# Class-conditioned attention, then conditioned gated FFN with low-rank adapters, split fp16

A Trainium2 kernel in raw Bass, and a series of changes to it. Each change is traced through the code, then its result is given.

The kernel runs two phases over groups of four batches held in `xr`, a ring of `RING` group slots in SBUF. Phase A computes attention two batches (one pair) at a time and adds the Wo product back into the ring; phase B reloads batches in an order sorted by class and applies the class-conditioned layer, the gate, the FFN and a low-rank term. Most matmul operands are split into a high and a low fp16 half: the scalar engine writes the high half, the vector engine the low half, and the tensor engine forms three products in PSUM. The sync engine loads and stores with DMAs, and the vector engine, the tensor engine and gpsimd together sort the class ids. Each engine runs its own program, with the first and last trips peeled off the loops, and only counted semaphores order one engine against another.

## The inputs

The reference program's inputs, by name, type and shape:

~~~text
x: float32 [128, 64, 1024]
itok_B_0_15: int32 [128]
L0_cond_weights: float32 [16, 64, 64]
L0_attn_Wqkv: float32 [1024, 768]
L0_attn_bqkv: float32 [768]
L0_attn_Wo: float32 [256, 1024]
L0_attn_bo: float32 [1024]
L0_cond2_weight: float32 [16, 1024, 1024]
L0_ffn_W: float32 [1024, 1024]
L0_ffn_b: float32 [1024]
L0_ffn_A: float32 [64, 1024]
L0_ffn_B: float32 [1024, 64]
L0_ffn_gate_w: float32 [4, 1024]
L0_ffn_gate_b: float32 [4]
~~~

## The kernel

This version passes the check below. Parts that the changes do not touch are left out, as marked.

~~~python
from contextlib import ExitStack
import concourse.bass as bass
from concourse import mybir
F32, F16, I32 = mybir.dt.float32, mybir.dt.float16, mybir.dt.int32
ALU = mybir.AluOpType
ACT = mybir.ActivationFunctionType
AX = mybir.AxisListType
P = 128
S = 64
T = 1024
K = T // P
DH = 256
NC = 16
R = 64
RANKS = (8, 16, 32, 64)
G4 = len(RANKS)
RG = R + G4
BT = K * S
PT2 = 2 * BT
GR = 2 * PT2
RING = 4
PART = 2
STAGE = 2
UNIT = PART * T
TS = 4
PIECES = ((0, T), (T, T + T // 2), (T + T // 2, 2 * T))
NPC = len(PIECES)
SX = 16.0
SZ = 4.0
SC = 16.0
SW = 256.0
SP = 256.0
SU = 32.0
SO = SZ * SU
SQ = SZ * SC
EXP_SCALE = 1.0 / (SQ * SQ * DH ** 0.5)
MASKED = -1.0e30
B_QK, B_V, B_O, B_F, NBIAS = 0, 4, 6, 14, 22
def wait(eng, sem, i, a, b):
    if isinstance(i, int):
        if a * i + b > 0:
            eng.wait_ge(sem, a * i + b)
    else:
        assert a + b > 0, "the first looped step would wait for nothing: peel it"
        eng.wait_ge(sem, a * i + b)
def build(nc, NB, x_in, ids_in, wc_in, wqkv_in, wo_in, w2_in, w_in, ag_in, bl_in, bias_in, gb_in, out, x1, ws):
    NP = NB // 2
    GA = NP // 2
    IA = GA // 2
    NSL, GB, IB = NP, GA, IA
    assert GA % RING == 0 and NB <= P
    HALF, NLOAD = NB // 2, NC + 1
    UNITS_A, UNITS = NC * TS, NC * TS + K // PART
    assert UNITS_A == NP
    FA = 8 * GA
    ctx = ExitStack()
    with ctx:
        def sb(name, shape, dt):
            return ctx.enter_context(nc.sbuf_tensor(name, shape, dt))
        def sem(name):
            return ctx.enter_context(nc.semaphore(name))
# ... lines 62 to 70 left out
        NQ = 3 * DH
# ... lines 72 to 129 left out
        def carve(rows_, n):
            taken[0] += n
            assert taken[0] <= 2 * K * P
            return scratch[0:rows_, taken[0] - n:taken[0]]
# ... lines 134 to 153 left out
        E_, CNT, ONE, UPTO, USED = (per_c[:, n:n + 1] for n in range(5))
        START = [per_c[:, 5 + n:6 + n] for n in range(2)]
        VALID = [per_c[:, 7 + n:8 + n] for n in range(2)]
        KEY = [per_c[:, 9 + n:10 + n] for n in range(2)]
        AT = [per_c[:, 11 + n:12 + n] for n in range(2)]
        late = sb("late", [1, 2], F32)
        order = sb("order", [1, NB + NSL + 3 * NLOAD + 2], I32)
        SRC, NEED, COND, STREAM, AFTER = 0, NB, NB + NSL, NB + NSL + NLOAD, NB + NSL + 2 * NLOAD
        BEGIN = AFTER + NLOAD
        S_OWN, S_SLOT, S_COUNT, S_UPTO, S_KEYS, S_ROWKEYS, S_SEGMENTS = 3, 10, 11, 12, 23, 24, 40
        bank = [ctx.enter_context(nc.psum_tensor(f"bank{n}", [P, 512], F32)) for n in range(8)]
        zps = [[bank[0], bank[1]], [bank[2], bank[3]]]
        qkps, chps, wops = bank[4], bank[5], [bank[6], bank[7]]
        c2ps, fps, gps, trps = bank[0:4], [bank[4], bank[5]], bank[6], bank[7]
        mtps = trps[:, 0:P].bitcast(F16)
        s_ids, s_bias, s_gb = sem("ids_loaded"), sem("biases_loaded"), sem("gate_bias_loaded")
        s_x_first = sem("x_of_pair_0_loaded")
        s_unit = [sem(f"weight_unit_{n}_loaded") for n in ("even", "odd")]
        s_wuh, s_wul = sem("unit_piece_hi"), sem("unit_piece_lo")
        s_us = [sem(f"weight_unit_{n}_stored") for n in ("even", "odd")]
        s_pt = [sem(f"condition_part{t}_loaded") for t in range(TS)]
        s_wh, s_wl = sem("weight_hi_made"), sem("weight_lo_made")
# ... lines 176 to 207 left out
                c = slice(n, n + T // 2)
                at = k * T + n
                chunks.append((wo_in[:, at:at + T // 2], early[:, K * NQ + at:K * NQ + at + T // 2],
                               wo_h[:, k, c], wo_l[:, k, c]))
        chunks.append((ag_in.rearrange("p (k n) -> p k n", k=K), late_f[:, 0:K * RG].rearrange("p (k n) -> p k n", k=K),
                       ag[:, :, 0:RG], ag[:, :, RG:2 * RG]))
        chunks.append((bl_in, late_f[:, T:2 * T], bl_h[:, :], bl_l[:, :]))
        NCH = len(chunks)
        s_chunk = [sem(f"chunk{n}_loaded") for n in range(NCH)]
        def unit_halves(q, final):
            if final is not None:
                return [wf[:, h * K * T + final * UNIT:h * K * T + (final + 1) * UNIT] for h in range(2)]
            return [split_w[:, q % 2, h, :] for h in range(2)]
        def group_cols(g, lo=0, n=GR):
            return xr[:, bass.ds((g % RING) * GR + lo, n)]
        def batch_view(i, q, b):
            v = group_cols(2 * i + q // 2, (q % 2) * PT2 + b * BT, BT)
            return v.rearrange("p (k s) -> p k s", k=K)
        def split_view(q, b, half):
            return xs[:, q % 2, :, half * P + b * S:half * P + (b + 1) * S]
        def chunk_view(g, m):
            return group_cols(g).rearrange("p (b k s) -> p b k s", b=4, k=K)[:, :, m, :]
        def group_before(i, u):
            if u == 1:
                return i, 0
            return None if isinstance(i, int) and i == 0 else (i - 1, 1)
        def out_share(q, n, last):
            if last and q >= 2:
                return [] if q == 2 else [2 * n, 2 * n + 1]
            return [4 * (q % 2) + n]
        def x_ready(eng, i, q, phase_b):
            u = (q // 2) % 2
            n = q // 4
            if phase_b and isinstance(i, int) and i == 0 and q < 2:
                eng.wait_ge(s_slots, 64)
            elif phase_b:
                wait(eng, s_x[u], i, 64, 16 * IA + 64 * (n + u))
            elif isinstance(i, int) and i == 0 and q == 0:
                eng.wait_ge(s_x_first, 16)
            else:
                wait(eng, s_x[u], i, 16, 16 * (n + 1))
        block = ctx.enter_context(nc.Block())
        @block.sync
        def _(sp):
            def load_x(i, u):
                sp.dma_start(group_cols(2 * i + u), x_in[bass.ds(2 * i + u, 1), :, :].rearrange("a p n -> (a p) n")
                             ).then_inc(s_x[u], 16)
            def load_mix(i, q):
                n = q % 4
                wait(sp, s_wcl, i, 4, q - 3)
                sp.sem_inc(s_turn_sp, 1)
                for b in range(2):
                    e = sp.value_load(idr_i[0:1, bass.ds(8 * i + 2 * q + b, 1)], min_val=0, max_val=NC - 1)
                    dst = wcf[b * S:(b + 1) * S, n, :].rearrange("p (t d) -> p t d", t=2)[:, :, b * S:(b + 1) * S]
                    src = wc_in[bass.ds(e, 1), :, :, :].rearrange("a c t d -> (a c) t d")
                    sp.dma_start(dst, src).then_inc(s_wc[n], 16)
            def load_chunk(n):
                src, dst, _, _ = chunks[n]
                sp.dma_start(dst, src).then_inc(s_chunk[n], 16)
            def store_x1(i, u):
                wait(sp, s_res, i, 16, 8 * (u + 1))
                sp.sem_inc(s_turn_sp, 1)
                sp.dma_start(x1[bass.ds(4 * (2 * i + u), 4), :, :].rearrange("b p n -> p b n"),
                             group_cols(2 * i + u).rearrange("p (b n) -> p b n", b=4)).then_inc(s_st[u], 16)
            def load_unit(i, q):
                if isinstance(i, int) and 4 * i + q >= UNITS_A:
# ... lines 274 to 278 left out
            def store_unit(i, q):
                dst = ws[bass.ds(i, 1), :, q, :, :].rearrange("a p h n -> (a p) h n")
                sp.dma_start(dst, split_w[:, q % 2, :, :]).then_inc(s_us[q % 2], 16)
            def unit_turn(i, q, load=True):
                wait(sp, s_wul, i, 4 * NPC, NPC * (q - 1))
                sp.sem_inc(s_turn_sp, 1)
# ... lines 285 to 288 left out
                if load:
                    load_unit(i, q)
            def batches(i, u):
                return [sp.value_load(order[0:1, bass.ds(SRC + 4 * (2 * i + u) + b, 1)], min_val=0, max_val=NB - 1)
                        for b in range(4)]
            sp.dma_start(idr_i[:, :], ids_in.to_broadcast([P, NB])).then_inc(s_ids, 16)
            sp.dma_start(idc_i[0:NB, :], ids_in.rearrange("a b -> b a")).then_inc(s_ids, 16)
            sp.dma_start(group_cols(0, 0, PT2), x_in[0, :, 0:PT2]).then_inc(s_x_first, 16)
            for n in range(2):
                load_chunk(n)
            sp.dma_start(bias[:, :], bias_in).then_inc(s_bias, 16)
            for n in range(2, 5):
                load_chunk(n)
            sp.dma_start(group_cols(0, PT2, PT2), x_in[0, :, PT2:GR]).then_inc(s_x[0], 16)
            sp.wait_ge(s_ids, 32)
            sp.wait_ge(s_zero, 1)
            load_chunk(5)
            load_mix(0, 0)
            for n in range(6, K):
                load_chunk(n)
            load_mix(0, 1)
            for n in range(2):
                sp.sem_inc(s_us[n], 16)
            load_unit(0, 0)
            load_x(0, 1)
            load_unit(0, 1)
            for n in range(K, NCH):
                load_chunk(n)
            for h in range(2):
                sp.dma_start(gb[:, h, :], gb_in.to_broadcast([P, G4])).then_inc(s_gb, 16)
            def body(i, first=False, last=False):
                for u in range(2):
                    if not last:
                        wait(sp, s_st[u], i, 16, 0)
                        sp.sem_inc(s_turn_sp, 1)
                        wait(sp, s_x[u], i, 16, 16)
                        sp.sem_inc(s_turn_sp, 1)
                        load_x(i + 1, u)
# ... lines 327 to 349 left out
            for h in range(2):
                sp.wait_ge(s_res, FA - 4 + 4 * h)
                n = slice(h * BT // 2, (h + 1) * BT // 2)
                sp.dma_start(x1[NB - 4:NB, :, n].rearrange("b p n -> p b n"), last_g[:, :, n]).then_inc(s_last, 16)
            def load_slots(i, u, rs):
                for b, r in enumerate(rs):
                    sp.dma_start(group_cols(2 * i + u, b * BT, BT),
                                 x1[bass.ds(r, 1), :, :].rearrange("a p n -> (a p) n")).then_inc(s_x[u], 16)
            def store_out(i, u):
                rs = batches(i, u)
                wait(sp, s_res, i, 16, FA + 8 * (u + 1))
                sp.sem_inc(s_turn_sp, 1)
                for b, r in enumerate(rs):
                    sp.dma_start(out[bass.ds(r, 1), :, :].rearrange("a p n -> (a p) n"),
                                 group_cols(2 * i + u, b * BT, BT)).then_inc(s_out[u], 16)
            sp.wait_ge(s_st[1], 16 * (IA - 1))
            sp.wait_ge(s_st[0], 16 * IA)
            sp.wait_ge(s_last, 33)
            load_slots(0, 1, seconds)
            for q in range(2, 4):
                sp.wait_ge(s_wul, NPC * (UNITS_A + q - 1))
                load_unit(IA, q)
            def body_b(i, first=False, last=False):
                for u in range(2):
                    if not last:
                        rs = batches(i + 1, u)
                        wait(sp, s_out[u], i, 64, 0)
                        sp.sem_inc(s_turn_sp, 1)
                        wait(sp, s_x[u], i, 64, 16 * IA + 64 * u)
                        sp.sem_inc(s_turn_sp, 1)
                        load_slots(i + 1, u, rs)
                    if u == 1:
                        store_out(i, 0)
                    elif not first:
                        store_out(i - 1, 1)
            body_b(0, first=True)
            with sp.Fori(1, IB - 1) as i:
                body_b(i)
            body_b(IB - 1, last=True)
            store_out(IB - 1, 1)
            for u in range(2):
                sp.wait_ge(s_out[u], 64 * IB)
        @block.gpsimd
        def _(pool):
            pool.memset(ident[:, :], 0.0).then_inc(s_pm0, 1)
            pool.memset(ones[:, :], 1.0).then_inc(s_pm0, 1)
            pool.memset(ONE, 1.0).then_inc(s_pm0, 1)
            pool.iota(cols[:, 0:1], pattern=[[0, 1]], base=0, channel_multiplier=1,
                      allow_small_or_imprecise_dtypes=True).then_inc(s_cst, 1)
            pool.iota(iota_e[:, :], pattern=[[1, NC]], base=0, channel_multiplier=0,
                      allow_small_or_imprecise_dtypes=True).then_inc(s_cst, 1)
            pool.iota(iota_s[:, :], pattern=[[1, NB]], base=0, channel_multiplier=0,
                      allow_small_or_imprecise_dtypes=True).then_inc(s_cst, 1)
            pool.iota(E_, pattern=[[0, 1]], base=0, channel_multiplier=1,
                      allow_small_or_imprecise_dtypes=True).then_inc(s_cst, 1)
            pool.wait_ge(s_pm0, 3)
            pool.affine_select(out=lower[:, :], in_=ones[:, 0:NB], compare_op=ALU.is_gt, fill=0.0, base=0,
# ... lines 407 to 419 left out
            def link(ins):
                done[0] += 1
                ins.then_inc(s_sort, 1)
                pool.wait_ge(s_sort, done[0])
            def find_segments():
                pool.wait_ge(s_sort, S_UPTO)
                link(pool.tensor_tensor(START[0], UPTO, CNT, ALU.subtract))
                link(pool.tensor_scalar(USED, CNT, 1.0, None, ALU.min))
# ... lines 428 to 436 left out
            def order_segments():
                pool.wait_ge(s_sort, S_ROWKEYS)
                done[0] = S_ROWKEYS
                for u in range(2):
# ... lines 441 to 449 left out
            def write_order():
                pool.wait_ge(s_sort, S_SEGMENTS + 1)
                done[0] = S_SEGMENTS + 1
                n = NB + 4 * NLOAD
# ... lines 454 to 472 left out
            PACE = 8
# ... lines 474 to 490 left out
            def first_slots():
# ... lines 492 to 501 left out
                for b, r in enumerate(rs):
                    pool.dma_start(group_cols(0, b * BT, BT),
                                   x1[bass.ds(r, 1), :, :].rearrange("a p n -> (a p) n")).then_inc(s_slots, 16)
            pool.wait_ge(s_wl, K + 4)
            pool.wait_ge(s_order, 1)
            load_condition(0)
# ... lines 508 to 513 left out
        def _(act):
            Copy, Iden = ACT.Copy, ACT.Identity
            def x_hi(i, q, phase_b=False):
                x_ready(act, i, q, phase_b)
                for b in range(2):
                    last = nc.scalar.activation(split_view(q, b, 0), batch_view(i, q, b), Copy, scale=SX)
                last.then_inc(s_xh, 1)
            def mix_hi(i, q):
                wait(act, s_wc[q % 4], i, 32, 32 * (q // 4 + 1))
                wait(act, s_u, i, 4, q - 1)
                nc.scalar.activation(wch[:, q % 2, :], wcf[:, q % 4, :], Copy, scale=SC).then_inc(s_wch, 1)
            def chunk_hi(n):
                _, src, hi, _ = chunks[n]
                act.wait_ge(s_chunk[n], 16)
                nc.scalar.activation(hi, src, Copy, scale=SW).then_inc(s_wh, 1)
            x_hi(0, 0)
            for n in range(K):
                chunk_hi(n)
                if n == 5:
                    mix_hi(0, 0)
                if n == 6:
                    x_hi(0, 1)
            def unit_hi(i, q, pieces, final=None):
                for c in pieces:
                    if c == 0:
                        wait(act, s_unit[q % 2], i, 32, 16 * (q // 2) + 16)
                        if final is None:
                            wait(act, s_us[q % 2], i, 32, 16 * (q // 2))
                    lo, hi = PIECES[c]
                    nc.scalar.activation(unit_halves(q, final)[0][:, lo:hi], stage[:, q % 2, lo:hi], Copy,
                                         scale=SW).then_inc(s_wuh, 1)
            def out_chunks(i, u, ms, phase_b=False):
                n0 = FA if phase_b else 0
                b0 = B_F if phase_b else B_O
                for m in ms:
# ... lines 549 to 551 left out
                    ring = chunk_view(2 * i + u, m)
                    nc.scalar.activation(ring, ring, Iden, bias=bias[:, b0 + m:b0 + m + 1]).then_inc(s_ft, 1)
            def z_hi(i, q):
                wait(act, s_z, i, 4, q + 1)
                for h in range(2):
                    e = nc.scalar.activation(zh[:, q % 2, h * 384:(h + 1) * 384], zps[q % 2][h][:, 0:384], Copy,
                                             scale=SZ / (SX * SW))
                e.then_inc(s_zh, 1)
            def a_step(i, q, last=False):
                u, j = q // 2, q % 2
                before = group_before(i, u)
                def oo(n):
                    if before:
                        out_chunks(*before, out_share(q, n, last))
                    elif n % 2 == 1:
                        chunk_hi(K + 2 * q + n // 2)
                end = last and q == 3
                if end:
                    oo(0)
                else:
                    unit_hi(i, q, (0, 1))
                wait(act, s_qk, i, 4, q + 1)
                for c in range(4):
                    e = nc.scalar.activation(qkh[:, c, :], qkps[:, c * P:(c + 1) * P], Iden, bias=biasq[:, c:c + 1])
                e.then_inc(s_qkh, 1)
                if not end:
                    mix_hi(i, q + 1)
                unit_hi(i, q, (0,) if end else (2,))
                oo(1 if end else 0)
                wait(act, s_sm, i, 4, q + 1)
                nc.scalar.activation(ex[:, :], sm[:, :], ACT.Exp, bias=soft[:, 0:1], scale=-1.0,
                                     accum_out=soft[:, 1:2]).then_inc(s_e, 1)
                if not (last and q >= 2):
                    x_hi(i, q + 2)
                oo(2 if end else 1)
                wait(act, s_t, i, 4, q + 1)
                nc.scalar.copy(pth[:, :], chps[:, 0:P]).then_inc(s_pth, 1)
                if end:
                    unit_hi(i, q, (1,))
                oo(3 if end else 2)
                wait(act, s_u, i, 4, q + 1)
                nc.scalar.activation(uh[:, :], chps[:, 0:P], Copy, scale=SU / (SC * SP)).then_inc(s_uh, 1)
                if end:
                    unit_hi(i, q, (2,))
                else:
                    z_hi(i, q + 1)
                    oo(3)
                wait(act, s_o, i, 4, q + 1)
                for c in range(2):
                    e = nc.scalar.activation(oh[:, u, c, j * P:(j + 1) * P], chps[:, c * P:(c + 1) * P], Iden,
                                             bias=biasq[:, 4 + c:5 + c])
                e.then_inc(s_oh, 1)
            def a_body(i, last=False):
                for q in range(4):
                    a_step(i, q, last)
            act.sem_inc(s_last, 1)
            act.wait_ge(s_bias, 16)
            nc.scalar.activation(biasq[:, 0:4], bias[:, B_QK:B_QK + 4], Copy, scale=SQ).then_inc(s_bq, 1)
            nc.scalar.activation(biasq[:, 4:6], bias[:, B_V:B_V + 2], Copy, scale=SO).then_inc(s_bq, 1)
            act.wait_ge(s_bq, 2)
            z_hi(0, 0)
# ... lines 613 to 617 left out
            def y_set(i, q, t):
                wait(act, s_c2, i, 16, 4 * q + t + 1 + TS)
                wait(act, s_yf, i, 16, 4 * q + t - 1)
                src = c2ps[t][:, :].rearrange("p (m h n) -> p m h n", m=2, h=2)
                nc.scalar.activation(tt[:, t % 2, :, :], src[:, :, 1, :], Copy, scale=1.0 / SW).then_inc(s_tt, 1)
                wait(act, s_yf, i, 16, 4 * q + t + 1)
                nc.scalar.copy(yh[:, q // 2, 2 * t:2 * t + 2, (q % 2) * P:(q % 2 + 1) * P], yf[:, t % 2, :, :]
                               ).then_inc(s_yh, 1)
            def gate_copy(i, q):
                wait(act, s_g, i, 4, q + 1)
                wait(act, s_gs, i, 4, q)
                nc.scalar.copy(gt[:, :], gps[:, RG:2 * RG]).then_inc(s_gt, 1)
            def gate_exp(i, u):
                wait(act, s_dd, i, 2, u + 1)
                nc.scalar.activation(ee[:, :, :], dd[:, :, :], ACT.Exp).then_inc(s_ee, 1)
            def middle_copy(i, u):
                wait(act, s_mt, i, 2, u + 1)
                nc.scalar.copy(mT[:, :], mtps).then_inc(s_mT, 1)
            def b_step(i, q, first=False, last=False):
# ... lines 637 to 646 left out
                if first and q == 0:
                    for n in range(2):
                        act.wait_ge(s_us[n], 16 + 16 * UNITS_A // 2)
                y_set(i, q, 1)
                if not (last and q == 3):
                    x_hi(i, q + 1, phase_b=True)
                if first and q == 0:
                    chunk_hi(K + 4)
                    chunk_hi(K + 5)
                y_set(i, q, 2)
                y_set(i, q, 3)
                if first and q < 2:
                    for n in range(2 * q, 2 * q + 2):
                        unit_hi(IA, n, range(NPC), n)
                if j == 0 and before:
                    middle_copy(pi, pu)
                if before:
                    out_chunks(pi, pu, range(4 * j, 4 * j + 4), phase_b=True)
            def b_body(i, first=False, last=False):
                for q in range(4):
                    b_step(i, q, first, last)
            x_hi(0, 0, phase_b=True)
# ... lines 669 to 677 left out
        def _(dve):
# ... lines 679 to 684 left out
            def link(ins):
                done[0] += 1
                ins.then_inc(s_sort, 1)
                dve.wait_ge(s_sort, done[0])
            def dve_copy(n, dst, src):
                dve.wait_ge(s_sp, n)
                return v.tensor_copy(dst, src)
# ... lines 692 to 707 left out
            def unit_lo(i, q, pieces, final=None):
                for c in pieces:
                    wait(dve, s_wuh, i, 4 * NPC, NPC * q + c + 1)
                    lo, hi = PIECES[c]
                    high, low = unit_halves(q, final)
                    v.scalar_tensor_tensor(out=low[:, lo:hi], in0=stage[:, q % 2, lo:hi], scalar=SW,
                                           in1=high[:, lo:hi], op0=ALU.mult, op1=ALU.subtract).then_inc(s_wul, 1)
            def x_lo(i, q, b, phase_b=False):
                x_ready(dve, i, q, phase_b)
                wait(dve, s_xh, i, 4, (NP if phase_b else 0) + q + 1)
                e = v.scalar_tensor_tensor(out=split_view(q, b, 1), in0=batch_view(i, q, b), scalar=SX,
                                           in1=split_view(q, b, 0), op0=ALU.mult, op1=ALU.subtract)
                if b == 1:
                    e.then_inc(s_xl, 1)
            def mix_lo(i, q):
                wait(dve, s_wch, i, 4, q + 1)
                v.scalar_tensor_tensor(out=wcl[:, q % 2, :], in0=wcf[:, q % 4, :], scalar=SC, in1=wch[:, q % 2, :],
                                       op0=ALU.mult, op1=ALU.subtract).then_inc(s_wcl, 1)
            def chunk_lo(n):
                _, src, hi, lo = chunks[n]
                dve.wait_ge(s_wh, n + 1)
                v.scalar_tensor_tensor(out=lo, in0=src, scalar=SW, in1=hi, op0=ALU.mult,
                                       op1=ALU.subtract).then_inc(s_wl, 1)
            link(dve_copy(1, CNT, trps[0:NC, 0:1]))
            for b in range(2):
                x_lo(0, 0, b)
            for n in range(K):
                chunk_lo(n)
                if n == 0:
                    link(dve_copy(2, UPTO, trps[0:NC, 0:1]))
                if n == 5:
                    mix_lo(0, 0)
                if n == 6:
                    for b in range(2):
                        x_lo(0, 1, b)
            def residual(i, u, ms, phase_b=False):
                n0 = FA if phase_b else 0
                for m in ms:
                    wait(dve, s_ft, i, 16, n0 + 8 * u + m + 1)
                    wait(dve, s_f, i, 16, n0 + 8 * u + m + 1)
                    ring = chunk_view(2 * i + u, m)
                    if phase_b:
                        cross = fps[m % 2][:, 2 * P:4 * P].rearrange("p (b s) -> p b s", b=4)
                        v.scalar_tensor_tensor(out=ring, in0=cross, scalar=1.0 / (SX * SW), in1=ring,
                                               op0=ALU.mult, op1=ALU.add).then_inc(s_fs, 1)
                        wait(dve, s_fs, i, 16, 8 * u + m + 1)
                    src, scale = (fps, 1.0 / (SX * SW)) if phase_b else (wops, 1.0 / (SO * SW))
                    v.scalar_tensor_tensor(out=ring, in0=src[m % 2][:, 0:2 * P].rearrange("p (b s) -> p b s", b=4),
                                           scalar=scale, in1=ring, op0=ALU.mult, op1=ALU.add).then_inc(s_res, 1)
            def z_lo(i, q):
                wait(dve, s_zh, i, 4, q + 1)
# ... lines 759 to 764 left out
            def a_step(i, q, last=False):
                u, j = q // 2, q % 2
                before = group_before(i, u)
                def oo(n):
                    if before:
                        residual(*before, out_share(q, n, last))
                    elif n % 2 == 1:
                        chunk_lo(K + 2 * q + n // 2)
                end = last and q == 3
                if end:
                    oo(0)
                else:
                    unit_lo(i, q, (0, 1))
                wait(dve, s_qkh, i, 4, q + 1)
                for c in range(4):
                    e = v.scalar_tensor_tensor(out=qkl[:, c, :], in0=qkps[:, c * P:(c + 1) * P],
                                               scalar=biasq[:, c:c + 1], in1=qkh[:, c, :], op0=ALU.add,
                                               op1=ALU.subtract)
                e.then_inc(s_qkl, 1)
                if end:
                    unit_lo(i, q, (0,))
                else:
                    mix_lo(i, q + 1)
                oo(1 if end else 0)
                wait(dve, s_s, i, 4, q + 1)
                dve.sem_inc(s_turn_dve, 1)
                v.tensor_tensor_reduce(out=sm[:, :], in0=chps[:, 0:P], in1=mask[:, :], scale=-EXP_SCALE,
                                       scalar=3.0e38, op0=ALU.add, op1=ALU.min,
                                       accum_out=soft[:, 0:1]).then_inc(s_sm, 1)
                wait(dve, s_e, i, 4, q + 1)
                v.reciprocal(soft[:, 2:3], soft[:, 1:2]).then_inc(s_r, 1)
                wait(dve, s_r, i, 4, q + 1)
                v.tensor_scalar(pn[:, :], ex[:, :], soft[:, 2:3], SP, ALU.mult, ALU.mult).then_inc(s_p, 1)
                if not end:
                    unit_lo(i, q, (2,))
                if not (last and q >= 2):
                    x_lo(i, q + 2, 0)
                oo(2 if end else 1)
                wait(dve, s_pth, i, 4, q + 1)
                v.tensor_tensor(ptl[:, :], chps[:, 0:P], pth[:, :], ALU.subtract).then_inc(s_ptl, 1)
                if not (last and q >= 2):
                    x_lo(i, q + 2, 1)
                if end:
                    unit_lo(i, q, (1,))
                oo(3 if end else 2)
                wait(dve, s_uh, i, 4, q + 1)
                v.scalar_tensor_tensor(out=ul[:, :], in0=chps[:, 0:P], scalar=SU / (SC * SP), in1=uh[:, :],
                                       op0=ALU.mult, op1=ALU.subtract).then_inc(s_ul, 1)
                if end:
                    unit_lo(i, q, (2,))
                else:
                    z_lo(i, q + 1)
                    oo(3)
                wait(dve, s_oh, i, 4, q + 1)
                for c in range(2):
                    e = v.scalar_tensor_tensor(out=ol[:, u, c, j * P:(j + 1) * P], in0=chps[:, c * P:(c + 1) * P],
                                               scalar=biasq[:, 4 + c:5 + c], in1=oh[:, u, c, j * P:(j + 1) * P],
                                               op0=ALU.add, op1=ALU.subtract)
                e.then_inc(s_ol, 1)
            def a_body(i, last=False):
                for q in range(4):
                    a_step(i, q, last)
            z_lo(0, 0)
            dve_copy(3, row_keys[:, :], trps[0:NC, 0:2 * NC]).then_inc(s_sort, 1)
            a_step(0, 0)
            dve_copy(4, rows[:, :], trps[0:1, 0:NB + 4 * NLOAD + NSL]).then_inc(s_sort, 1)
            for q in range(1, 4):
                a_step(0, q)
# ... lines 833 to 837 left out
            def y_set(i, q, t):
                wait(dve, s_yl, i, 16, 4 * q + t - 1)
                wait(dve, s_tt, i, 16, 4 * q + t + 1)
                src = c2ps[t][:, :].rearrange("p (m h n) -> p m h n", m=2, h=2)
                v.scalar_tensor_tensor(out=yf[:, t % 2, :, :], in0=src[:, :, 0, :], scalar=1.0 / SW, in1=tt[:, t % 2, :, :],
                                       op0=ALU.mult, op1=ALU.add).then_inc(s_yf, 1)
                wait(dve, s_yh, i, 16, 4 * q + t + 1)
                c = slice((q % 2) * P, (q % 2 + 1) * P)
                v.tensor_tensor(yl[:, q // 2, 2 * t:2 * t + 2, c], yf[:, t % 2, :, :], yh[:, q // 2, 2 * t:2 * t + 2, c],
                                ALU.subtract).then_inc(s_yl, 1)
            def gate_sum(i, q):
                wait(dve, s_gt, i, 4, q + 1)
                v.tensor_tensor(gs[:, q % 2, :], gps[:, 0:RG], gt[:, :], ALU.add).then_inc(s_gs, 1)
            STEPS = 12
            def gating(i, u, part):
                n = [0 if part == 1 else 5]
                def link(ins):
                    n[0] += 1
                    ins.then_inc(s_chain, 1)
                    wait(dve, s_chain, i, 2 * STEPS, u * STEPS + n[0])
# ... lines 858 to 893 left out
            def b_step(i, q, first=False, last=False):
# ... lines 895 to 901 left out
                    gate_sum(i - 1, 3)
                if j == 0 and before:
                    gating(pi, pu, 1)
                y_set(i, q, 1)
                if j == 0 and before:
                    gating(pi, pu, 2)
                if not (last and q == 3):
                    for b in range(2):
                        x_lo(i, q + 1, b, phase_b=True)
                if first and q == 0:
                    chunk_lo(K + 4)
                    chunk_lo(K + 5)
                y_set(i, q, 2)
                y_set(i, q, 3)
                if first and q < 2:
                    for n in range(2 * q, 2 * q + 2):
                        unit_lo(IA, n, range(NPC), n)
                if before:
                    residual(pi, pu, range(4 * j, 4 * j + 4), phase_b=True)
            def b_body(i, first=False, last=False):
                for q in range(4):
                    b_step(i, q, first, last)
            for b in range(2):
                x_lo(0, 0, b, phase_b=True)
            b_body(0, first=True)
# ... lines 927 to 934 left out
        def _(pe):
            mm = nc.tensor.matmul
            def three(dst, pairs):
                n = len(pairs)
                for k, (ah, al, bh, bl) in enumerate(pairs):
                    mm(dst, ah, bh, start=(k == 0), stop=False)
                    mm(dst, ah, bl, start=False, stop=False)
                    e = mm(dst, al, bh, start=False, stop=(k == n - 1))
                return e
            def sort_counts():
                pe.wait_ge(s_cst, 9)
                pe.wait_ge(s_sort, S_OWN)
                mm(trps[0:NC, 0:1], own[0:NB, :], ones[0:NB, 0:1], start=True, stop=True).then_inc(s_sp, 1)
            def sort_upto():
                pe.wait_ge(s_sort, S_COUNT)
                mm(trps[0:NC, 0:1], tri[:, NC:2 * NC], CNT, start=True, stop=True).then_inc(s_sp, 1)
            def sort_keys():
                pe.wait_ge(s_sort, S_KEYS)
                mm(trps[0:NC, 0:2 * NC], ones[0:NC, 0:NC], diag[:, :], start=True, stop=True).then_inc(s_sp, 1)
            def sort_rows():
                pe.wait_ge(s_sort, S_SEGMENTS)
                mm(trps[0:1, 0:NB], cols[0:NB, 0:1], hot[0:NB, :], start=True, stop=True)
                for r, by in enumerate(((E_, E_), (None, ONE), START, (ONE, ONE))):
                    dst = trps[0:1, NB + r * NLOAD:NB + (r + 1) * NLOAD]
                    for u in range(2):
                        if by[u] is not None:
                            mm(dst, by[u], load_hot[u], start=(u == 0 or by[0] is None), stop=(u == 1))
                dst = trps[0:1, NB + 4 * NLOAD:NB + 4 * NLOAD + NSL]
                for u in range(2):
                    last = mm(dst, ONE, begun[u], start=(u == 0), stop=(u == 1))
                last.then_inc(s_sp, 1)
            def z_part(i, q, ks, start_up=False):
# ... lines 967 to 969 left out
                for k in ks:
                    if start_up:
                        pe.wait_ge(s_wl, k + 1)
                    a, b = xs[:, q % 2, k, 0:P], xs[:, q % 2, k, P:2 * P]
                    for lhs, rhs in ((a, wq_h), (a, wq_l), (b, wq_h)):
                        for h in range(2):
                            e = mm(zps[q % 2][h][:, 0:384], lhs, rhs[:, k, h * 384:(h + 1) * 384],
                                   start=(k == 0 and lhs is a and rhs is wq_h),
                                   stop=(k == K - 1 and lhs is b))
                if ks[-1] == K - 1:
                    e.then_inc(s_z, 1)
            def out_products(i, u, ms):
                wait(pe, s_ol, i, 4, 2 * u + 2)
                for m in ms:
                    wait(pe, s_res, i, 16, 8 * u + m - 1)
                    c = slice(m * P, (m + 1) * P)
                    three(wops[m % 2][:, 0:2 * P],
                          [(wo_h[:, d, c], wo_l[:, d, c], oh[:, u, d, :], ol[:, u, d, :]) for d in range(2)]
                          ).then_inc(s_f, 1)
            def a_step(i, q, last=False):
                u, j = q // 2, q % 2
                more = not (last and q == 3)
                zz = (lambda *ks: z_part(i, q + 1, ks)) if more else (lambda *ks: None)
                r = q % 2
                before = group_before(i, u)
                def oo(n):
                    if before:
                        out_products(*before, out_share(q, n, last))
                zz(0, 1)
                if not more:
                    oo(0)
                wait(pe, s_zl, i, 4, q + 1)
                wait(pe, s_wcl, i, 4, q + 1)
                for c in range(4):
                    d = slice(c * P, (c + 1) * P)
                    e = three(qkps[:, d], [(zh[:, r, d], zl[:, r, d], wch[:, r, 0:P], wcl[:, r, 0:P])])
                e.then_inc(s_qk, 1)
                if not more:
                    pe.wait_ge(s_z, NP)
                    pe.sem_inc(s_c2, TS - 1)
                zz(2, 3)
                oo(0 if more else 1)
                wait(pe, s_qkl, i, 4, q + 1)
                wait(pe, s_ol, i, 4, q)
                three(chps[:, 0:P], [(qkh[:, c, :], qkl[:, c, :], qkh[:, 2 + c, :], qkl[:, 2 + c, :])
                                     for c in range(2)]).then_inc(s_s, 1)
                zz(4, 5)
                oo(1 if more else 2)
                wait(pe, s_p, i, 4, q + 1)
                nc.tensor.transpose(chps[:, 0:P], pn[:, :], ident[:, :]).then_inc(s_t, 1)
                zz(6)
                oo(2 if more else 3)
                wait(pe, s_ptl, i, 4, q + 1)
                three(chps[:, 0:P], [(wch[:, r, P:2 * P], wcl[:, r, P:2 * P], pth[:, :], ptl[:, :])]).then_inc(s_u, 1)
                zz(7)
                if more:
                    oo(3)
                wait(pe, s_ul, i, 4, q + 1)
                for c in range(2):
                    d = slice(2 * DH + c * P, 2 * DH + (c + 1) * P)
                    e = three(chps[:, c * P:(c + 1) * P], [(zh[:, r, d], zl[:, r, d], uh[:, :], ul[:, :])])
                e.then_inc(s_o, 1)
            def a_body(i, last=False):
                for q in range(4):
                    a_step(i, q, last)
            sort_counts()
            sort_upto()
            z_part(0, 0, range(K), start_up=True)
            sort_keys()
            a_step(0, 0)
            sort_rows()
            a_step(0, 1)
            pe.wait_ge(s_wl, K + 4)
            pe.wait_ge(s_sort, S_SEGMENTS + 1)
            a_step(0, 2)
            a_step(0, 3)
            with pe.Fori(1, IA - 1) as i:
                a_body(i)
            a_body(IA - 1, last=True)
            out_products(IA - 1, 1, range(K))
            def cond_set(i, q, t, need):
                pe.wait_ge(s_pt[t], 16 * need)
                wait(pe, s_yf, i, 16, 4 * q + t - 3)
# ... lines 1053 to 1066 left out
            def gate(i, q):
# ... lines 1068 to 1070 left out
                if isinstance(i, int) and i == 0 and q == 0:
                    pe.wait_ge(s_wl, NCH)
                for k in range(K):
                    mm(gps[:, 0:2 * RG], yh[:, u, k, c], ag[:, k, :], start=(k == 0), stop=False)
# ... lines 1075 to 1077 left out
            def transposes(i, u):
                wait(pe, s_m, i, 4, 2 * u + 2)
                for h in range(2):
                    e = nc.tensor.transpose(mtps[:, h * P:(h + 1) * P], mhl[:, h, :], ident16[:, :])
                e.then_inc(s_mt, 1)
            def ffn_main(i, u, m):
                if isinstance(i, int) and i == 0 and u == 0 and m == 0:
                    pe.wait_ge(s_wul, NPC * UNITS)
                wait(pe, s_res, i, 16, FA + 8 * u + m - 1)
                c = slice(m * P, (m + 1) * P)
                for k in range(K):
# ... lines 1089 to 1091 left out
            def ffn_lora(i, u, m):
# ... lines 1093 to 1095 left out
                mm(dst, bl_h[:, c], mT[:, :], start=False, stop=False)
                mm(dst, bl_l[:, c], mT[:, :], start=False, stop=True).then_inc(s_f, 1)
            def ffn(i, u, ms):
                for m in ms:
                    ffn_main(i, u, m)
                    ffn_lora(i, u, m)
            def b_step(i, q, first=False):
                u, j = q // 2, q % 2
                pi, pu = (i, 0) if u == 1 else (i - 1, 1)
# ... lines 1105 to 1118 left out
            def b_body(i, first=False):
                for q in range(4):
                    b_step(i, q, first)
# ... lines 1122 to 1133 left out
def kernel(x, itok_B_0_15, L0_cond_weights, L0_attn_Wqkv, L0_attn_bqkv, L0_attn_Wo, L0_attn_bo, L0_cond2_weight,
# ... lines 1135 to 1140 left out
    NB = x.shape[0]
    def chunked(w):
        return np.ascontiguousarray(w.reshape(-1, P, w.shape[1]).transpose(1, 0, 2).reshape(P, -1))
# ... lines 1144 to 1161 left out
    args = {n: nc.dram_tensor(n, v.shape, mybir.dt.from_np(v.dtype), kind="ExternalInput").ap()
            for n, v in arrays.items()}
    out = nc.dram_tensor("out", [NB, P, BT], F32, kind="ExternalOutput").ap()
    x1 = nc.dram_tensor("x1", [NB, P, BT], F32, kind="Internal").ap()
    ws = nc.dram_tensor("ws", [NC, P, TS, 2, K * T // TS], mybir.dt.float16, kind="Internal").ap()
# ... lines 1167 to 1171 left out
~~~

## The check

Each version is built for the chip and then run in the instruction-level simulator with its race detector on. The run must end, and the outputs must be finite and agree with the reference within bounds. A version can fail by a data race (a PSUM bank conflict among them), a semaphore race, a deadlock, NaN or inf, wrong values, a read of memory that it has not written, or a refusal by the build. The simulator fills memory that was never written with NaN and refuses most reads of bytes that still belong to an earlier tile.

## Change 1, to the kernel above

~~~diff
--- before.py
+++ after.py
@@ -980,6 +980,9 @@
                     e.then_inc(s_z, 1)
             def out_products(i, u, ms):
                 wait(pe, s_ol, i, 4, 2 * u + 2)
+                if isinstance(i, int) and i == 0 and u == 0 and 0 in ms:
+                    pe.wait_ge(s_wl, K + 4)
+                    pe.wait_ge(s_sort, S_SEGMENTS + 1)
                 for m in ms:
                     wait(pe, s_res, i, 16, 8 * u + m - 1)
                     c = slice(m * P, (m + 1) * P)
@@ -1039,8 +1042,6 @@
             a_step(0, 0)
             sort_rows()
             a_step(0, 1)
-            pe.wait_ge(s_wl, K + 4)
-            pe.wait_ge(s_sort, S_SEGMENTS + 1)
             a_step(0, 2)
             a_step(0, 3)
             with pe.Fori(1, IA - 1) as i:
~~~

The tensor engine's waits on `s_wl` and `s_sort` move from before `a_step(0, 2)` into `out_products`, at the call for step 0, group 0 that includes chunk 0. Two things are to be checked: whether nothing issued between the old and new places reads a Wo chunk or writes `bank[7]`, and whether the guarded call comes before every other `out_products` call.

`a_step(0, 2)` issues, ahead of its first `oo(0)`, the calls `zz(0, 1)`, the query and key products, and `zz(2, 3)`. These write `zps[1]`, which is `bank[2]` and `bank[3]`, and `qkps`, which is `bank[4]`. They read `xs`, `wq_h`, `wq_l`, `zh`, `zl`, `wch` and `wcl`. So no Wo chunk is read there, and `bank[7]`, which `dve_copy(4, ...)` reads as `trps`, is not written.

`group_before(0, 0)` returns `None`, so `oo` does nothing in `a_step(0, 0)` and `a_step(0, 1)`. In `a_step(0, 2)`, `before` is `(0, 0)` and `out_share(2, 0, False)` is `[0]`, so `oo(0)` is `out_products(0, 0, [0])`. It meets all parts of the new condition and is the first call in the tensor engine's program, so every later call stands behind its two waits.

The waits are also met. The vector engine splits chunks 8 and 9 in `a_step(0, 0)` and 10 and 11 in `a_step(0, 1)`, which makes `s_wl` 12, or `K + 4`. The copy into `rows` between those steps raises `s_sort`. Neither needs a product of `a_step(0, 2)`.

Verdict: it passes the check.

Result: the version passed the check.

## Change 2, to the kernel above

~~~diff
--- before.py
+++ after.py
@@ -25,6 +25,7 @@
 TS = 4
 PIECES = ((0, T), (T, T + T // 2), (T + T // 2, 2 * T))
 NPC = len(PIECES)
+TAIL = ((0, 4), (4, 6), (6, 8))
 SX = 16.0
 SZ = 4.0
 SC = 16.0
@@ -386,9 +387,14 @@
             with sp.Fori(1, IB - 1) as i:
                 body_b(i)
             body_b(IB - 1, last=True)
-            store_out(IB - 1, 1)
-            for u in range(2):
-                sp.wait_ge(s_out[u], 64 * IB)
+            rs = batches(IB - 1, 1)
+            for lo, hi in TAIL:
+                sp.wait_ge(s_res, FA + 16 * IB - K + hi)
+                for b, r in enumerate(rs):
+                    sp.dma_start(out[bass.ds(r, 1), :, lo * S:hi * S].rearrange("a p n -> (a p) n"),
+                                 group_cols(GB - 1, b * BT + lo * S, (hi - lo) * S)).then_inc(s_out[1], 16)
+            sp.wait_ge(s_out[0], 64 * IB)
+            sp.wait_ge(s_out[1], 64 * (IB - 1 + len(TAIL)))
         @block.gpsimd
         def _(pool):
             pool.memset(ident[:, :], 0.0).then_inc(s_pm0, 1)
@@ -529,10 +535,8 @@
             x_hi(0, 0)
             for n in range(K):
                 chunk_hi(n)
-                if n == 5:
-                    mix_hi(0, 0)
-                if n == 6:
-                    x_hi(0, 1)
+            mix_hi(0, 0)
+            x_hi(0, 1)
             def unit_hi(i, q, pieces, final=None):
                 for c in pieces:
                     if c == 0:
~~~

The last group's output is stored in three column ranges, each after its own `s_res` wait, and the scalar engine runs `mix_hi(0, 0)` and `x_hi(0, 1)` after the whole start-up loop of `chunk_hi` calls. Two things are to be checked: whether each `s_res` threshold and the final `s_out` totals match the columns stored, and whether `mix_lo(0, 0)`, still between `chunk_lo` calls, gets its `s_wch` without a circular wait.

`residual` adds one to `s_res` per chunk, in rising `m`, eight per group. Group `GB - 1` is group `2 * IB - 1`, so its chunk `m` brings `s_res` to `FA + 16 * IB - 8 + m + 1`. The thresholds with `hi` 4, 6 and 8 are reached after chunks 3, 5 and 7. `chunk_view` puts chunk `m` of batch `b` at column `b * BT + m * S`, so each range stores exactly chunks `lo` to `hi - 1`, while later residuals write other columns. `s_out[1]` gets 64 from each of `IB - 1` calls of `store_out`, then 3 × 4 × 16 = 192, which is the awaited `64 * (IB - 1 + len(TAIL))`. `s_out[0]` still gets `64 * IB`.

After `chunk_lo(5)` the vector engine waits for `s_wch` 1, and after `chunk_lo(6)` for `s_xh` 2. The scalar engine now supplies both behind `chunk_hi(7)`. To get there it waits on `s_x_first`, `s_chunk[n]`, `s_wc[0]` and `s_x[0]` only, because the `s_u` threshold is -1 and is skipped. The sync engine's two `load_mix` waits on `s_wcl`, for -3 and -2, are skipped too. That path needs none of the delayed vector instructions, so no circle forms.

Verdict: it passes the check.

Result: the version passed the check.

## Change 3, on top of change 1

~~~diff
--- before.py
+++ after.py
@@ -908,13 +908,10 @@
                 if not (last and q == 3):
                     for b in range(2):
                         x_lo(i, q + 1, b, phase_b=True)
-                if first and q == 0:
-                    chunk_lo(K + 4)
-                    chunk_lo(K + 5)
                 y_set(i, q, 2)
                 y_set(i, q, 3)
-                if first and q < 2:
-                    for n in range(2 * q, 2 * q + 2):
+                if first and q == 0:
+                    for n in range(2, 4):
                         unit_lo(IA, n, range(NPC), n)
                 if before:
                     residual(pi, pu, range(4 * j, 4 * j + 4), phase_b=True)
@@ -1042,6 +1039,8 @@
             a_step(0, 0)
             sort_rows()
             a_step(0, 1)
+            pe.wait_ge(s_wl, K + 4)
+            pe.wait_ge(s_sort, S_SEGMENTS + 1)
             a_step(0, 2)
             a_step(0, 3)
             with pe.Fori(1, IA - 1) as i:
~~~

The vector engine drops `chunk_lo(K + 4)` and `chunk_lo(K + 5)` from `b_step` and calls final `unit_lo` only for units 2 and 3, at `q == 0`; the tensor engine waits before `a_step(0, 2)` again. Two things are to be checked: whether `s_wl` still reaches `NCH` with `ag` and `bl_l` complete, and whether `unit_lo`'s waits can be met and `s_wul` reaches `NPC * UNITS`.

`gate(0, 0)` waits for `s_wl` at `NCH`, which is 14, since `ag` and `bl` are chunks 12 and 13. Phase A splits chunks 0 to 11, and the two removed calls were numbers 12 and 13. `s_wl` stays at 12 and the tensor engine parks at that wait. The waits put back before `a_step(0, 2)` ask for `s_wl` at 12 and `s_sort` at 41 and are met.

With `NP` = 64 and `IA` = 16, phase A leaves `s_wuh` and `s_wul` at 192. At `q == 0` the vector engine calls `unit_lo(IA, 2, ...)`, which waits for `s_wuh` at 12 × 16 + 6 + 1 = 199. The scalar engine splits units 0 and 1 there, reaching 198, and keeps unit 2 for `b_step(0, 1)`. In that step any `y_set(0, 1, t)` waits for `s_yf` at 5 or more. The vector engine, still in `b_step(0, 0)`, has raised it to 4.

The circle is closed: the vector engine needs unit 2's high half, and the scalar engine needs the vector engine's next `y_set`. The sync engine also waits for `s_wul` 195 before `load_unit(IA, 2)`, and unit 0's low half is never made. Either fault alone stops the run; neither waits on the other.

Verdict: it deadlocks.

Result: the version deadlocked.

~~~text
DeadlockException: Deadlock detected!
simulate(): machine quiescent with 45 timeline(s) still parked — deadlock:
  core 0 I-2005: parked on SemWait { wait: SyncWait { sync_type: semaphore, id: 166, ant_name: Some("y_set_done"), wait_mode: sem_ge_reg, wait_value: None, wait_reg: Some("Pool_tmp_2002") }, receive_overhead_ns: 8 }
  core 0 I-4237: parked on SemWait { wait: SyncWait { sync_type: semaphore, id: 168, ant_name: Some("y_summed"), wait_mode: sem_ge_imm, wait_value: Some(5), wait_reg: None }, receive_overhead_ns: 8 }
  core 0 I-4239: parked on DeviceAcquire { device: Engine { engine: Activation, component: WAIT_STAGE }, role: OTHER, parts: DeviceParts { mask: 65535, mode: 0 } }
[cut]
~~~

## Change 4, on top of change 2

~~~diff
--- before.py
+++ after.py
@@ -164,7 +164,7 @@
         S_OWN, S_SLOT, S_COUNT, S_UPTO, S_KEYS, S_ROWKEYS, S_SEGMENTS = 3, 10, 11, 12, 23, 24, 40
         bank = [ctx.enter_context(nc.psum_tensor(f"bank{n}", [P, 512], F32)) for n in range(8)]
         zps = [[bank[0], bank[1]], [bank[2], bank[3]]]
-        qkps, chps, wops = bank[4], bank[5], [bank[6], bank[7]]
+        qps, kps, chps, wops = bank[4], [bank[0], bank[2]], bank[5], [bank[6], bank[7]]
         c2ps, fps, gps, trps = bank[0:4], [bank[4], bank[5]], bank[6], bank[7]
         mtps = trps[:, 0:P].bitcast(F16)
         s_ids, s_bias, s_gb = sem("ids_loaded"), sem("biases_loaded"), sem("gate_bias_loaded")
@@ -215,6 +215,8 @@
         chunks.append((bl_in, late_f[:, T:2 * T], bl_h[:, :], bl_l[:, :]))
         NCH = len(chunks)
         s_chunk = [sem(f"chunk{n}_loaded") for n in range(NCH)]
+        def qk_block(r, c):
+            return qps[:, c * P:(c + 1) * P] if c < 2 else kps[r][:, (c - 2) * P:(c - 1) * P]
         def unit_halves(q, final):
             if final is not None:
                 return [wf[:, h * K * T + final * UNIT:h * K * T + (final + 1) * UNIT] for h in range(2)]
@@ -300,13 +302,13 @@
             sp.dma_start(bias[:, :], bias_in).then_inc(s_bias, 16)
             for n in range(2, 5):
                 load_chunk(n)
-            sp.dma_start(group_cols(0, PT2, PT2), x_in[0, :, PT2:GR]).then_inc(s_x[0], 16)
             sp.wait_ge(s_ids, 32)
             sp.wait_ge(s_zero, 1)
             load_chunk(5)
             load_mix(0, 0)
             for n in range(6, K):
                 load_chunk(n)
+            sp.dma_start(group_cols(0, PT2, PT2), x_in[0, :, PT2:GR]).then_inc(s_x[0], 16)
             load_mix(0, 1)
             for n in range(2):
                 sp.sem_inc(s_us[n], 16)
@@ -576,8 +578,9 @@
                     unit_hi(i, q, (0, 1))
                 wait(act, s_qk, i, 4, q + 1)
                 for c in range(4):
-                    e = nc.scalar.activation(qkh[:, c, :], qkps[:, c * P:(c + 1) * P], Iden, bias=biasq[:, c:c + 1])
-                e.then_inc(s_qkh, 1)
+                    e = nc.scalar.activation(qkh[:, c, :], qk_block(q % 2, c), Iden, bias=biasq[:, c:c + 1])
+                    if c % 2 == 1:
+                        e.then_inc(s_qkh, 1)
                 if not end:
                     mix_hi(i, q + 1)
                 unit_hi(i, q, (0,) if end else (2,))
@@ -739,11 +742,9 @@
                 chunk_lo(n)
                 if n == 0:
                     link(dve_copy(2, UPTO, trps[0:NC, 0:1]))
-                if n == 5:
-                    mix_lo(0, 0)
-                if n == 6:
-                    for b in range(2):
-                        x_lo(0, 1, b)
+            mix_lo(0, 0)
+            for b in range(2):
+                x_lo(0, 1, b)
             def residual(i, u, ms, phase_b=False):
                 n0 = FA if phase_b else 0
                 for m in ms:
@@ -779,9 +780,9 @@
                     oo(0)
                 else:
                     unit_lo(i, q, (0, 1))
-                wait(dve, s_qkh, i, 4, q + 1)
                 for c in range(4):
-                    e = v.scalar_tensor_tensor(out=qkl[:, c, :], in0=qkps[:, c * P:(c + 1) * P],
+                    wait(dve, s_qkh, i, 8, 2 * q + c // 2 + 1)
+                    e = v.scalar_tensor_tensor(out=qkl[:, c, :], in0=qk_block(q % 2, c),
                                                scalar=biasq[:, c:c + 1], in1=qkh[:, c, :], op0=ALU.add,
                                                op1=ALU.subtract)
                 e.then_inc(s_qkl, 1)
@@ -984,6 +985,9 @@
                     e.then_inc(s_z, 1)
             def out_products(i, u, ms):
                 wait(pe, s_ol, i, 4, 2 * u + 2)
+                if isinstance(i, int) and i == 0 and u == 0 and 0 in ms:
+                    pe.wait_ge(s_wl, K + 4)
+                    pe.wait_ge(s_sort, S_SEGMENTS + 1)
                 for m in ms:
                     wait(pe, s_res, i, 16, 8 * u + m - 1)
                     c = slice(m * P, (m + 1) * P)
@@ -1006,7 +1010,7 @@
                 wait(pe, s_wcl, i, 4, q + 1)
                 for c in range(4):
                     d = slice(c * P, (c + 1) * P)
-                    e = three(qkps[:, d], [(zh[:, r, d], zl[:, r, d], wch[:, r, 0:P], wcl[:, r, 0:P])])
+                    e = three(qk_block(r, c), [(zh[:, r, d], zl[:, r, d], wch[:, r, 0:P], wcl[:, r, 0:P])])
                 e.then_inc(s_qk, 1)
                 if not more:
                     pe.wait_ge(s_z, NP)
@@ -1043,8 +1047,6 @@
             a_step(0, 0)
             sort_rows()
             a_step(0, 1)
-            pe.wait_ge(s_wl, K + 4)
-            pe.wait_ge(s_sort, S_SEGMENTS + 1)
             a_step(0, 2)
             a_step(0, 3)
             with pe.Fori(1, IA - 1) as i:
~~~

The key blocks move to `bank[0]`/`bank[2]`, `s_qkh` rises twice per step, and several start-up loads, splits and tensor-engine waits move later. Two things are to be checked: whether `zps[r][0]` is fully read before key products overwrite it, and those are read before the next `z_part` there, and whether each `s_qkh` wait matches the new increments and covers the block read.

`kps[r]` is `zps[r][0]`. Step `q` writes keys to `kps[q % 2]` after `wait(pe, s_zl, i, 4, q + 1)`. `zl` is the low half of pair `q`, and `z_lo` itself opens with a wait on `s_zh`, raised after `z_hi` has read both banks. So z is consumed first. Meanwhile `zz` accumulates pair `q + 1` in the other two banks, out of reach of the key products' bank-wide `start`. The bank's next `z_part` is issued in step `q + 1` (after the last two steps the next writer is phase B's `cond_set`), in either case after step `q` waited for `s_qkl` at `q + 1`, raised once all four blocks are read.

The scalar engine raises `s_qkh` after `c` = 1 and 3: to `8i + 2q + 1` and `8i + 2q + 2`. The vector engine waits `2 * q + c // 2 + 1` with factor 8, so blocks 0 and 1 take the first value and 2 and 3 the second. While the scalar engine reads keys, the vector engine reads `bank[4]`.

The moved half load still adds 16 once, with no sync-engine wait on its readers. `mix_lo(0, 0)` and `x_lo(0, 1)` follow highs made after `chunk_hi(7)`. The tensor waits precede the first product of `out_products`.

Verdict: it passes the check.

Result: the version passed the check.

## Change 5, on top of change 4

~~~diff
--- before.py
+++ after.py
@@ -985,9 +985,6 @@
                     e.then_inc(s_z, 1)
             def out_products(i, u, ms):
                 wait(pe, s_ol, i, 4, 2 * u + 2)
-                if isinstance(i, int) and i == 0 and u == 0 and 0 in ms:
-                    pe.wait_ge(s_wl, K + 4)
-                    pe.wait_ge(s_sort, S_SEGMENTS + 1)
                 for m in ms:
                     wait(pe, s_res, i, 16, 8 * u + m - 1)
                     c = slice(m * P, (m + 1) * P)
~~~

The tensor engine's waits on `s_wl` and `s_sort` at the first `out_products` call are removed, leaving its waits on `s_ol` and `s_res`. Two things are to be checked: whether `s_ol` reaching 2 implies that both halves of every Wo chunk are written, and whether it also implies that the copy from `trps` into `rows` has finished before `out_products` writes `bank[7]`.

The vector engine raises `s_ol` once per step, on the last of two `ol` instructions, so the value 2 comes at the end of its `a_step(0, 1)`. Before that, its `oo(1)` and `oo(3)` have run `chunk_lo` for 8 and 9 in `a_step(0, 0)` and for 10 and 11 in `a_step(0, 1)`. These are the four Wo chunks. Each `chunk_lo` first waits for `s_wh` at `n + 1`, so the scalar engine's `wo_h` part is finished before the `wo_l` part starts.

The Trainium skill states that VectorE's queue is strict FIFO. The `c = 1` instruction, the one that carries the increment, stands behind `chunk_lo(11)` in that queue. So, the queue being strict FIFO, `s_ol` at 2 covers both halves of every Wo chunk.

`dve_copy(4, rows[:, :], ...)` stands between `a_step(0, 0)` and the loop that begins with `a_step(0, 1)`. It waits for `s_sp` at 4, the increment of `sort_rows`, and many vector instructions follow it before `s_ol` reaches 2. The first write of `bank[7]` after `sort_rows` is chunk 1 of `out_products(0, 0, ...)`, behind that wait, so `trps` has already been read.

Verdict: it passes the check.

Result: the version passed the check.

## Change 6, to the kernel above

~~~diff
--- before.py
+++ after.py
@@ -299,13 +299,13 @@
             sp.dma_start(bias[:, :], bias_in).then_inc(s_bias, 16)
             for n in range(2, 5):
                 load_chunk(n)
-            sp.dma_start(group_cols(0, PT2, PT2), x_in[0, :, PT2:GR]).then_inc(s_x[0], 16)
             sp.wait_ge(s_ids, 32)
             sp.wait_ge(s_zero, 1)
             load_chunk(5)
             load_mix(0, 0)
             for n in range(6, K):
                 load_chunk(n)
+            sp.dma_start(group_cols(0, PT2, PT2), x_in[0, :, PT2:GR]).then_inc(s_x[0], 16)
             load_mix(0, 1)
             for n in range(2):
                 sp.sem_inc(s_us[n], 16)
@@ -653,10 +653,12 @@
                 if first and q == 0:
                     chunk_hi(K + 4)
                     chunk_hi(K + 5)
+                if not (last and q == 3):
+                    x_hi(i, q + 1, phase_b=True)
                 y_set(i, q, 2)
                 y_set(i, q, 3)
-                if first and q < 2:
-                    for n in range(2 * q, 2 * q + 2):
+                if first and q == 0:
+                    for n in range(2, 4):
                         unit_hi(IA, n, range(NPC), n)
                 if j == 0 and before:
                     middle_copy(pi, pu)
@@ -735,11 +737,9 @@
                 chunk_lo(n)
                 if n == 0:
                     link(dve_copy(2, UPTO, trps[0:NC, 0:1]))
-                if n == 5:
-                    mix_lo(0, 0)
-                if n == 6:
-                    for b in range(2):
-                        x_lo(0, 1, b)
+            mix_lo(0, 0)
+            for b in range(2):
+                x_lo(0, 1, b)
             def residual(i, u, ms, phase_b=False):
                 n0 = FA if phase_b else 0
                 for m in ms:
~~~

The second-half load of group 0 and the vector engine's first `mix_lo` and `x_lo(0, 1)` move later; the scalar engine's `b_step` gains an `x_hi` call and limits final `unit_hi` to units 2 and 3, at `q == 0`. Two things are to be checked: whether `s_xh` still counts one finished split per pair, and whether `s_wuh` and `wf` still cover every unit that `unit_lo` awaits.

In the scalar engine's `b_step`, `x_hi(i, q + 1, phase_b=True)` already follows `y_set(i, q, 1)`, and the diff adds the same call again before `y_set(i, q, 2)`. In `b_step(0, 0)` both calls write `split_view(1, b, 0)` in `xs`. Between them stand `chunk_hi(12)` and `chunk_hi(13)`, with waits on `s_chunk`, and the second call waits for `s_slots` at 64, a load count. None of these follows from the first write, so the second write of `xs` is unordered against it.

The values written are equal, but the count is wrong as well. `s_xh` goes from 65 to 67 for pair 1 alone, and 67 is what `x_lo(0, 2)` awaits, so that wait no longer shows that its high half exists.

For the units, `s_wuh` stands at 192 after phase A and `unit_lo(IA, 0, ...)` awaits 193. The scalar engine now starts with unit 2, whose load the sync engine holds until `s_wul` is 195, which needs unit 0. That is a second fault, a circle, but it lies behind `y_set(i, q, 3)`, later than the repeated `x_hi`. The start-up moves add no circle.

Verdict: it fails with a data race.

Result: the version failed with a data race.

~~~text
RaceCondition: Single-core race (core 0)
WRITE(xs) without proper synchronization with prior op WRITE(xs) which is Activation instruction #1365, but this WRITE is only synchronized with Activation instructions through #1363.
Prior Instruction I-4209 : ACT Activation wait:S[first_slots_loaded]>=64 out=[dt.float16@xs_set+2048:[[4096, 128], [256, 8], [1, 64]]] in=[dt.float32@xr_set+1024:[[8192, 128], [1, 512]], 0, 16, 0] func=ActivationFunctionType.Copy 
Current Instruction I-4216 : ACT Activation wait:S[first_slots_loaded]>=64 out=[dt.float16@xs_set+2048:[[4096, 128], [256, 8], [1, 64]]] in=[dt.float32@xr_set+1024:[[8192, 128], [1, 512]], 0, 16, 0] func=ActivationFunctionType.Copy 
~~~
